# A change to a kernel

A Trainium2 kernel in Tile for eight cores. Each change is traced through the code before it is run; then its result is given, and at the end why.

## The inputs

From the reference program:

~~~python
kernel_name = 'mk_perceiver_d1_seqx_r2_0a805f'
~~~

The reference program's inputs, by name, type and shape, before any split over the cores:

~~~text
x: bfloat16 [64, 32, 512]
ctx_768: bfloat16 [64, 257, 384]
L0_xattn_w_q: bfloat16 [512, 1024]
L0_xattn_w_k: bfloat16 [384, 1024]
L0_xattn_w_v: bfloat16 [384, 1024]
L0_xattn_w_o: bfloat16 [1024, 512]
L0_xattn_b_o: bfloat16 [512]
L0_attn_w_attn: bfloat16 [512, 1536]
L0_attn_w_proj: bfloat16 [512, 512]
L0_attn_decay_raw: bfloat16 [16]
L0_ffn_w1: bfloat16 [512, 2048]
L0_ffn_b1: bfloat16 [2048]
L0_ffn_w2: bfloat16 [2048, 512]
L0_ffn_b2: bfloat16 [512]
~~~

## The kernel

This version passes the check below.

~~~python
import numpy as np
import concourse.tile as tile
from concourse import mybir
from concourse.masks import make_identity
F32 = mybir.dt.float32
BF16 = mybir.dt.bfloat16
FP16 = mybir.dt.float16
I32 = mybir.dt.int32
I16 = mybir.dt.int16
ACT = mybir.ActivationFunctionType
OP = mybir.AluOpType
AX = mybir.AxisListType
E = mybir.EngineType
NB = 8
T = 32
C = 512
DC = 384
KV = 257
H = 16
GROUP = [list(range(8))]
RND = 49152.0
def input_shard_spec():
    eight = ("core_a", "core_b", "hbm")
    return {"x": (eight, None, None), "ctx_768": (eight, None, None)}
def kernel(tc, ins, outs):
    nc = tc.nc
    pe, dve, act, pool, sp = nc.tensor, nc.vector, nc.scalar, nc.gpsimd, nc.sync
    out = outs[0]
    x_d = ins["x"][:, :, :].flatten_outer_dims().rearrange("(n p) c -> p n c", p=128)
    ctx_d = ins["ctx_768"]
    def w_view(name, p=128):
        return ins[name][:, :].rearrange("(k p) n -> p k n", p=p)
    dist = np.maximum(np.arange(T)[:, None] - np.arange(T)[None, :], 0)
    l1p_np = np.tile(np.log1p(dist.astype(np.float32)), (4, 1)).astype(np.float32)
    caus_np = np.tile(np.where(np.arange(T)[None, :] > np.arange(T)[:, None], -1e30, 0.0), (4, 1)).astype(np.float32)
    l1p_d = nc.inline_tensor(l1p_np, name="l1p_tab")
    caus_d = nc.inline_tensor(caus_np, name="caus_tab")
    with (
        tc.tile_pool(name="w", bufs=1) as wp,
        tc.tile_pool(name="a", bufs=1) as ap,
        tc.tile_pool(name="wk", bufs=2) as wk,
        tc.psum_pool(name="ps", bufs=1) as ps,
    ):
        def psS(tag="S"):
            return ps.tile([128, 2, 512], F32, name="psS", tag=tag, bufs=2 if tag == "S" else 1)
        def psT(tag="u"):
            return ps.tile([128, 1024], BF16, name="psT", tag=tag)
        def psM(tag="u"):
            return ps.tile([128, 512], F32, name="psM", tag=tag)
        xb = ap.tile([128, 2, C], BF16, name="xb")
        sp.dma_start(out=xb[:, 0, :], in_=x_d[:, 0, :])
        act.dma_start(out=xb[:, 1, :], in_=x_d[:, 1, :])
        ctxa = ap.tile([128, NB, 2, DC], BF16, name="ctxa", tag="ctxa")
        ctx = [ctxa[:, b, :, :] for b in range(NB)]
        def load_ctx(b):
            sp.dma_start(out=ctx[b], in_=ctx_d[b, 0:256, :].rearrange("(k p) d -> p k d", p=128))
        wqk = [wp.tile([128, 7, 256], BF16, name=f"wqk{r}", tag=f"w1_{r}") for r in range(4)]
        wq = [t[:, 0:4, :] for t in wqk]
        wkk = [t[:, 4:7, :] for t in wqk]
        def load_qk(r):
            sp.dma_start(out=wkk[r], in_=w_view("L0_xattn_w_k")[:, :, r * 256:(r + 1) * 256])
            sp.dma_start(out=wq[r], in_=w_view("L0_xattn_w_q")[:, :, r * 256:(r + 1) * 256])
        ctxl = ap.tile([8, DC], BF16, name="ctxl")
        dr = wp.tile([128, H], BF16, name="dr")
        l1p = wp.tile([128, T], F32, name="l1p")
        caus = wp.tile([128, T], F32, name="caus")
        ctxlb = wp.tile([128, NB, DC], BF16, name="ctxlb", tag="w2")
        load_qk(0)
        act.dma_start(out=ctxl[:], in_=ctx_d[:, 256, :])
        load_ctx(0)
        act.dma_start(out=dr[:], in_=ins["L0_attn_decay_raw"][:].partition_broadcast(128))
        load_ctx(1)
        act.dma_start(out=l1p[:], in_=l1p_d[:, :])
        act.dma_start(out=caus[:], in_=caus_d[:, :])
        load_ctx(2)
        load_ctx(3)
        sp.dma_start(out=ctxlb[:], in_=ctx_d[:, 256, :].partition_broadcast(128))
        load_qk(1)
        load_qk(2)
        load_qk(3)
        wv = wp.tile([128, 3, 1024], BF16, name="wv")
        sp.dma_start(out=wv[:], in_=w_view("L0_xattn_w_v"))
        for b in range(4, NB):
            load_ctx(b)
        bo_b = wp.tile([128, C], BF16, name="bo_b")
        sp.dma_start(out=bo_b[:], in_=ins["L0_xattn_b_o"][:].partition_broadcast(128))
        wo = wp.tile([128, 8, C], BF16, name="wo", tag="wo")
        sp.dma_start(out=wo[:], in_=w_view("L0_xattn_w_o"))
        wa = wp.tile([128, 4, 3 * C], BF16, name="wa", tag="wa")
        sp.dma_start(out=wa[:], in_=w_view("L0_attn_w_attn"))
        wpj = wp.tile([128, 4, C], BF16, name="wpj")
        sp.dma_start(out=wpj[:], in_=w_view("L0_attn_w_proj"))
        ident = wp.tile([128, 128], BF16, name="ident")
        make_identity(nc, ident[:])
        nhalf = wp.tile([128, 2], F32, name="nhalf")
        pool.memset(nhalf[:], -0.5)
        ones = wp.tile([128, 128], BF16, name="ones")
        dve.memset(ones[:], 1.0)
        b2r = wp.tile([128, C], BF16, name="b2r")
        pool.memset(b2r[:], 0.0)
        for g in range(2):
            pw = psM("tu"[g])
            for i in range(22):
                pe.matmul(pw[:, 0:128], ones[:], ones[:], start=True, stop=True)
        def layernorm(src, dstT, col, tag="u", split=False):
            st = wk.tile([128, 6], F32, name="ln_st")
            dve.bn_stats(st[:], src)
            mv = wk.tile([128, 2], F32, name="ln_mv")
            dve.bn_aggr(mv[:], st[:])
            ve = wk.tile([128, 1], F32, name="ln_ve")
            dve.tensor_scalar(ve[:], mv[:, 1:2], 1e-5, None, op0=OP.add)
            rs = wk.tile([128, 1], F32, name="ln_rs")
            pool.tensor_tensor(rs[:], ve[:], nhalf[:, 0:1], op=OP.pow)
            if split:
                yield
            xn = wk.tile([128, C], BF16, name="ln_xn")
            dve.tensor_scalar(xn[:], src, mv[:, 0:1], rs[:, 0:1], op0=OP.subtract, op1=OP.mult)
            yield
            pt = psT(tag)
            for k in range(4):
                pe.transpose(pt[:, k * 128:(k + 1) * 128], xn[:, k * 128:(k + 1) * 128], ident[:])
            (dve.tensor_copy if split else act.copy)(dstT[:, :, col:col + 128], pt[:, 0:512].rearrange("p (k t) -> p k t", k=4))
            yield
        def layernorm2(src, dstT):
            mv = wk.tile([128, 2, 2], F32, name="ln2_mv", bufs=1)
            ve = wk.tile([128, 2], F32, name="ln2_ve", bufs=1)
            rs = wk.tile([128, 2], F32, name="ln2_rs", bufs=1)
            for n in range(2):
                st = wk.tile([128, 6], F32, name="ln_st")
                dve.bn_stats(st[:], src[:, n, :])
                dve.bn_aggr(mv[:, n, :], st[:])
            dve.tensor_scalar(ve[:], mv[:, :, 1], 1e-5, None, op0=OP.add)
            pool.tensor_tensor(rs[:], ve[:], nhalf[:], op=OP.pow)
            for n in range(2):
                xn = wk.tile([128, C], BF16, name="ln_xn")
                dve.tensor_scalar(xn[:], src[:, n, :], mv[:, n, 0:1], rs[:, n:n + 1], op0=OP.subtract, op1=OP.mult)
                pt = psT("tu"[n])
                for k in range(4):
                    pe.transpose(pt[:, k * 128:(k + 1) * 128], xn[:, k * 128:(k + 1) * 128], ident[:])
                dve.tensor_copy(dstT[:, :, n * 128:(n + 1) * 128], pt[:, 0:512].rearrange("p (k t) -> p k t", k=4))
        def run(gen):
            for _ in gen:
                pass
        xnT = ap.tile([128, 4, 256], BF16, name="xnT")
        ctxTa = ap.tile([128, NB, 3, KV], BF16, name="ctxTa", tag="ctxTa")
        ctxT = [ctxTa[:, b, :, :] for b in range(NB)]
        ctxlT = ap.tile([128, 3, NB], BF16, name="ctxlT")
        def prep_last():
            pt = psT()
            for d in range(3):
                pe.transpose(pt[:, d * 8:(d + 1) * 8], ctxl[:, d * 128:(d + 1) * 128], ident[0:8, 0:8])
            dve.tensor_copy(ctxlT[:], pt[:, 0:24].rearrange("p (d b) -> p d b", d=3))
        def prep_ctx(b, tag="t"):
            pt = psT(tag)
            for d in range(3):
                for k in range(2):
                    pe.transpose(pt[:, d * 256 + k * 128:d * 256 + (k + 1) * 128], ctx[b][:, k, d * 128:(d + 1) * 128], ident[:])
            cp = act.copy if b % 2 else dve.tensor_copy
            cp(ctxT[b][:, :, 0:256], pt[:, 0:768].rearrange("p (d k) -> p d k", d=3))
            pool.tensor_copy(ctxT[b][:, :, 256:257], ctxlT[:, :, b:b + 1])
        def sub_ctx(b):
            eng = dve if b < 2 else pool
            eng.tensor_tensor(ctx[b], ctx[b], ctxlb[:, b:b + 1, :].to_broadcast([128, 2, DC]), op=OP.subtract)
        qkT = [ap.tile([128, 3, NB, 128], BF16, name=f"qkT{r}", tag=f"qkT{r}") for r in range(4)]
        pcT = [[ap.tile([128, 3, 4, 128], BF16, name=f"pcT{n}_{r}", tag=f"pcT{n}_{r}") for r in range(4)] for n in range(2)]
        wkTs = {}
        def make_wkT(r):
            wkT = wkTs[r] = wk.tile([128, 2, DC], BF16, name="wkT")
            pt = psT("u")
            for m in range(2):
                for d in range(3):
                    o = m * DC + d * 128
                    pe.transpose(pt[:, o:o + 128], wkk[r][:, d, m * 128:(m + 1) * 128], ident[:])
            dve.tensor_copy(wkT[:], pt[:, 0:768].rearrange("p (m d) -> p m d", m=2))
        def make_qk(r):
            wkT = wkTs[r]
            qT = wk.tile([128, 2, 256], BF16, name="qT")
            pm = psM("t")
            for m in range(2):
                for k in range(4):
                    pe.matmul(pm[:, m * 256:(m + 1) * 256], wq[r][:, k, m * 128:(m + 1) * 128], xnT[:, k, :],
                              start=(k == 0), stop=(k == 3))
            for m in range(2):
                if r == 0 and m == 1:
                    dve.tensor_scalar(qT[:, m, :], pm[:, m * 256:(m + 1) * 256], 0.125, None, op0=OP.mult)
                elif r == 0:
                    act.mul(qT[:, m, :], pm[:, m * 256:(m + 1) * 256], 0.125)
            if r:
                act.mul(qT[:], pm[:].rearrange("p (m t) -> p m t", m=2), 0.125)
            for d in range(3):
                S = psS()
                for m in range(2):
                    for par in range(2):
                        p = slice(64 * par, 64 * par + 64)
                        pe.matmul(S[:, par, m * 256:(m + 1) * 256], wkT[p, m, d * 128:(d + 1) * 128], qT[p, m, :],
                                  start=True, stop=True)
                cp = dve.tensor_copy if d == 1 else act.copy
                cp(qkT[r][:, d, :, :].rearrange("p b (j t) -> p j b t", j=4),
                   S[:].rearrange("p a (m b t) -> p (a m) b t", m=2, b=NB))
        units = [(b0, r) for r in range(4) for b0 in (0, 2)] + [(b0, r) for r in range(4) for b0 in (4, 6)]
        live = {}
        def stage_a(u):
            b0, r = units[u]
            S = psS()
            for i in range(2):
                for d in range(3):
                    pe.matmul(S[:, i, 0:KV], qkT[r][:, d, b0 + i, :], ctxT[b0 + i][:, d, :], start=(d == 0), stop=(d == 2))
            nmx = wk.tile([128, 2], F32, name="nmx", bufs=4)
            dve.tensor_reduce(nmx[:], S[:, :, 0:KV], axis=AX.X, op=OP.max, negate=True)
            P = wk.tile([128, 2, KV + 3], BF16, name="P", bufs=4)
            sm = wk.tile([128, 2], F32, name="sm", bufs=4)
            rsm = wk.tile([128, 2], F32, name="rsm", bufs=4)
            for i in range(2):
                act.activation(P[:, i, 0:KV], S[:, i, 0:KV], ACT.Exp, bias=nmx[:, i:i + 1], accum_out=sm[:, i:i + 1])
            dve.reciprocal(rsm[:], sm[:])
            for i in range(2):
                (dve, pool)[i].tensor_scalar(P[:, i, 0:256], P[:, i, 0:256], rsm[:, i:i + 1], None, op0=OP.mult)
            live[u] = P
        def stage_c(u):
            P = live[u]
            pt = psT("t")
            PT = wk.tile([128, 4, 128], BF16, name="PT", bufs=3)
            for i in range(2):
                for k in range(2):
                    o = (i * 2 + k) * 128
                    pe.transpose(pt[:, o:o + 128], P[:, i, k * 128:(k + 1) * 128], ident[:])
            cp = dve.tensor_copy if u < 12 else act.copy
            cp(PT[:], pt[:, 0:512].rearrange("p (k r) -> p k r", k=4))
            live[u] = PT
        def stage_d(u):
            b0, r = units[u]
            PT = live.pop(u)
            O = psS("O")
            for i in range(2):
                for d in range(3):
                    for k in range(2):
                        pe.matmul(O[:, i, d * 128:(d + 1) * 128], ctx[b0 + i][:, k, d * 128:(d + 1) * 128], PT[:, i * 2 + k, :],
                                  start=(k == 0), stop=(k == 1))
            act.copy(pcT[b0 // 4][r][:, :, b0 % 4:b0 % 4 + 2, :].rearrange("p d b r -> p b d r"),
                     O[:, :, 0:DC].rearrange("p b (d r) -> p b d r", d=3))
        vl = ap.tile([128, 8, NB], F32, name="vl")
        def make_vl():
            pm = psM()
            for i in range(8):
                for d in range(3):
                    pe.matmul(pm[:, i * 8:(i + 1) * 8], wv[:, d, i * 128:(i + 1) * 128], ctxlT[:, d, :], start=(d == 0), stop=(d == 2))
            dve.tensor_copy(vl[:], pm[:, 0:64].rearrange("p (i b) -> p i b", i=8))
        oT = [ap.tile([128, 8, 128], BF16, name=f"oT{n}") for n in range(2)]
        x1 = [ap.tile([128, C], F32, name=f"x1_{n}") for n in range(2)]
        PARTS = ((0, 4), (4, 6), (6, 8))
        def xproj(n, g, pm=None):
            if g == 0:
                pool.tensor_tensor(x1[n][:], xb[:, n, :], bo_b[:], op=OP.add)
            h0, h1 = PARTS[g]
            w = h1 - h0
            pm = psM("u") if pm is None else pm
            for i in range(w):
                hp = h0 + i
                r, m = hp // 2, hp % 2
                for d in range(3):
                    for par in range(2):
                        h = hp * 2 + par
                        o = (par * 2 + m) * T
                        pe.matmul(pm[par * 64:par * 64 + 64, i * 128:(i + 1) * 128], wv[:, d, h * 64:(h + 1) * 64],
                                  pcT[n][r][:, d, :, o:o + T], start=(d == 0), stop=(d == 2))
            dve.tensor_tensor(oT[n][:, h0:h1, :].rearrange("p i (b t) -> p i b t", b=4),
                              pm[:, 0:w * 128].rearrange("p (i b t) -> p i b t", i=w, b=4),
                              vl[:, h0:h1, n * 4:(n + 1) * 4].unsqueeze(3).to_broadcast([128, w, 4, T]), op=OP.add)
        def wo_first(n, pm=None):
            pm = psM("u") if pm is None else pm
            for i in range(4):
                pe.matmul(pm[:], oT[n][:, i, :], wo[:, i, :], start=(i == 0), stop=False)
            return pm
        def wo_last(n, pm):
            for i in range(4, 8):
                pe.matmul(pm[:], oT[n][:, i, :], wo[:, i, :], start=False, stop=(i == 7))
            dve.tensor_tensor(x1[n][:], pm[:], x1[n][:], op=OP.add)
        def late_proj(n, pm):
            xproj(n, 2, psM("t")[:, 0:256])
            yield
            wo_last(n, pm)
            yield
        mask = ap.tile([128, 4, 4, T], F32, name="mask")
        def make_mask():
            ab = ap.tile([128, H], F32, name="dk_ab")
            act.activation(ab[:], dr[:], ACT.Abs)
            ex = ap.tile([128, H], F32, name="dk_ex")
            act.activation(ex[:], ab[:], ACT.Exp, scale=-1.0)
            lg = ap.tile([128, H], F32, name="dk_lg")
            act.activation(lg[:], ex[:], ACT.Ln, bias=1.0)
            mx = ap.tile([128, H], F32, name="dk_mx")
            pool.tensor_scalar(mx[:], dr[:], 0.0, None, op0=OP.max)
            dec = ap.tile([128, H], F32, name="dk_dec")
            pool.tensor_tensor(dec[:], mx[:], lg[:], op=OP.add)
            dperm = dec[:].rearrange("p (q s) -> p s q", s=4)
            for s in range(4):
                pool.tensor_tensor(mask[:, s, :, :], dperm[:, s, :].unsqueeze(2).to_broadcast([128, 4, T]),
                                   l1p[:].unsqueeze(1).to_broadcast([128, 4, T]), op=OP.mult)
            act.activation(mask[:], mask[:], ACT.Ln, bias=1.0)
            for s in range(4):
                pool.tensor_tensor(mask[:, s, :, :], caus[:].unsqueeze(1).to_broadcast([128, 4, T]), mask[:, s, :, :], op=OP.subtract)
        x2 = x1
        SC = float(1.0 / np.sqrt(np.float32(32.0)))
        mhl = ap.tile([128, 2, 4 * 4 * T], BF16, name="mhl")
        def split_mask():
            flat = mask[:].rearrange("p s h k -> p (s h k)")
            pool.tensor_copy(mhl[:, 0, :], flat)
            pool.tensor_tensor(mhl[:, 1, :], flat, mhl[:, 0, :], op=OP.subtract)
        def selfattn(n, fine):
            xT = wk.tile([128, 4, 128], BF16, name="saxT")
            yield from layernorm(x1[n][:], xT, 0, split=fine)
            qk = wk.tile([128, 8, 128], BF16, name="saqk")
            for g in range(2):
                pm = psS("OS"[g])[:, 0, :] if fine else psM() if g == 0 else psS()[:, 0, :]
                for i in range(4):
                    for k in range(4):
                        c0 = (g * 4 + i) * 128
                        pe.matmul(pm[:, i * 128:(i + 1) * 128], wa[:, k, c0:c0 + 128], xT[:, k, :], start=(k == 0), stop=(k == 3))
                if g == 0:
                    dve.tensor_scalar(qk[:, 0:4, :], pm[:, 0:512].rearrange("p (i t) -> p i t", i=4), SC, None, op0=OP.mult)
                elif fine:
                    act.copy(qk[:, 4:6, :], pm[:, 0:256].rearrange("p (i t) -> p i t", i=2))
                    dve.tensor_copy(qk[:, 6:8, :], pm[:, 256:512].rearrange("p (i t) -> p i t", i=2))
                else:
                    act.copy(qk[:, 4:8, :], pm[:, 0:512].rearrange("p (i t) -> p i t", i=4))
                yield
            if fine:
                warm = wk.tile([128, 1], F32, name="sawarm", bufs=1)
                act.activation(warm[:], nhalf[:, 0:1], ACT.Exp)
            sc = wk.tile([128, 4, 4, T], F32, name="sasc")
            pT = wk.tile([128, H * T], BF16, name="sapT")
            hs = [sc[:, s2 * 2:s2 * 2 + 2, :, :].rearrange("p s h k -> p (s h) k") for s2 in range(2)]
            mx = [wk.tile([128, 2, 4], F32, name="samx") for _ in hs]
            ssum = [wk.tile([128, H // 2], F32, name="sasum") for _ in hs]
            rsum = [wk.tile([128, H // 2], F32, name="sarsum") for _ in hs]
            pb = [wk.tile([128, H * T // 2], BF16, name="sapb") for _ in hs]
            def wide8(t):
                return t[:].unsqueeze(2).to_broadcast([128, H // 2, T])
            def value():
                pm = psM()
                for k in range(4):
                    pe.matmul(pm[:, 0:512], xT[:, k, :], wa[:, k, 1024:1536], start=(k == 0), stop=(k == 3))
                V = wk.tile([128, C], BF16, name="saV")
                return pm, V
            if fine:
                pm, V = value()
            Ss = []
            def top(i):
                dve.tensor_reduce(mx[i][:], Ss[i][:, :, 0:128].rearrange("p s (h k) -> p s h k", h=4), axis=AX.X, op=OP.max)
            def less(i):
                dve.tensor_tensor(sc[:, i * 2:i * 2 + 2, :, :], Ss[i][:, :, 0:128].rearrange("p s (h k) -> p s h k", h=4),
                                  mx[i][:].unsqueeze(3).to_broadcast([128, 2, 4, T]), op=OP.subtract)
                act.activation(hs[i], hs[i], ACT.Exp)
            for s2 in range(2):
                S = psS("OS"[s2] if fine else "S")
                Ss.append(S)
                for ss in range(2):
                    for j in range(2):
                        o = (s2 * 2 + ss) * 128
                        pe.matmul(S[:, ss, 0:128], ident[:], mhl[:, j, o:o + 128], start=(j == 0), stop=False)
                if fine and s2 == 0:
                    continue
                for i in ((0, 1) if fine else (s2,)):
                    for hq in range(4):
                        for b in range(4):
                            for ss in range(2):
                                s = i * 2 + ss
                                r = slice(32 * s, 32 * s + 32)
                                cb = slice(32 * b, 32 * b + 32)
                                pe.matmul(Ss[i][cb, ss, hq * 32:(hq + 1) * 32], qk[r, hq, cb], qk[r, 4 + hq, cb], start=False, stop=(hq == 3),
                                          tile_position=(32 * s, 32 * b))
                if not fine:
                    top(s2)
                    less(s2)
                yield
            if fine:
                for i in range(2):
                    top(i)
                for i in range(2):
                    less(i)
            else:
                pm, V = value()
            act.copy(V[:], pm[:, 0:512])
            yield
            for i in range(2):
                dve.tensor_reduce(ssum[i][:], hs[i], axis=AX.X, op=OP.add)
            for i in range(2):
                dve.reciprocal(rsum[i][:], ssum[i][:])
            for i in range(2):
                dve.tensor_tensor(pb[i][:].rearrange("p (h k) -> p h k", h=H // 2), hs[i], wide8(rsum[i]), op=OP.mult)
            for i in range(2):
                dve.transpose(pT[:, i * 256:(i + 1) * 256], pb[i][:])
            yield
            yT = wk.tile([128, 4, 128], BF16, name="sayT")
            for b2 in range(2):
                Y = psS("OS"[b2] if fine else "S")
                for hq in range(4):
                    for s in range(4):
                        for bb in range(2):
                            b = b2 * 2 + bb
                            r = slice(32 * b, 32 * b + 32)
                            h = 4 * hq + s
                            j = 4 * s + hq
                            pe.matmul(Y[32 * s:32 * s + 32, bb, hq * 32:(hq + 1) * 32], V[r, h * 32:(h + 1) * 32],
                                      pT[r, j * 32:(j + 1) * 32], start=True, stop=True, tile_position=(32 * b, 32 * s))
                cp = dve.tensor_copy if fine and b2 else act.copy
                cp(yT[:, :, b2 * 64:(b2 + 1) * 64].rearrange("p h (b q) -> p b h q", b=2),
                   Y[:, :, 0:128].rearrange("p b (h q) -> p b h q", h=4))
                yield
            pm = psM()
            for k in range(4):
                pe.matmul(pm[:], yT[:, k, :], wpj[:, k, :], start=(k == 0), stop=(k == 3))
            dve.tensor_tensor(x2[n][:], pm[:], x1[n][:], op=OP.add)
            yield
        yo = [[ap.tile([128, 256], BF16, name=f"yo{n}_{c}") for c in range(2)] for n in range(2)]
        def ffn(n, sizes, tags, script):
            xT = wk.tile([128, 4, 128], BF16, name="ffxT")
            yield from layernorm(x2[n][:], xT, 0, "tu"[n], split=(n == 1))
            yT = ap.tile([128, 16, 128], BF16, name=f"ffyT{n}", tag=f"qkT{n + 1}")
            po = psM("tu"[n])
            st = {}
            ng = len(sizes)
            starts = [sum(sizes[:g]) for g in range(ng)]
            def up(g):
                w = sizes[g] * 128
                S = psS(tags[g % len(tags)])
                for i in range(sizes[g]):
                    f = starts[g] + i
                    o = S[:, 0, i * 128:(i + 1) * 128]
                    for k in range(4):
                        pe.matmul(o, w1[k][:, f * 128:(f + 1) * 128], xT[:, k, :], start=(k == 0), stop=False)
                    pe.matmul(o, b1r[:, f * 128:(f + 1) * 128], ones[:], start=False, stop=True)
                st[g] = S
            def fixed(g):
                w = sizes[g] * 128
                nn = nbuf[n][:, g % (4 - n), 0:w]
                act.mul(nn, st[g][:, 0, 0:w], 256.0)
                st[g] = [nn]
            def knot(g):
                w = sizes[g] * 128
                nn = st[g][0]
                fb = ap.tile([128, 3, 512], FP16, name="ffn_b", tag=f"pcT{n}_{g % 4}")
                ff, g0, g1 = fb[:, 0, :].bitcast(I16), fb[:, 1, :], fb[:, 2, :]
                kk = kbuf[:, g % 2, 0:w]
                dve.tensor_scalar(kk, nn, -64, None, op0=OP.bitwise_and)
                st[g] = [ff[:, 0:w], g0[:, 0:w], g1[:, 0:w], kk, nn]
            def frac(g):
                ff, g0, g1, kk, nn = st[g]
                dve.tensor_scalar(ff, nn.bitcast(I16)[:, 0::2], 63, None, op0=OP.bitwise_and)
            def gelu(g):
                ff, g0, g1, kk, nn = st[g]
                act.activation(g0, kk, ACT.Gelu, scale=1.0 / 256)
                act.activation(g1, kk, ACT.Gelu, scale=1.0 / 256, bias=0.25)
            slow = (0, 1, 2) if n == 0 else (1, 2)
            def diff(g):
                ff, g0, g1, kk, nn = st[g]
                (pool if g in slow else dve).tensor_tensor(g1, g1, g0, op=OP.subtract)
            def edge(g):
                ff, g0, g1, kk, nn = st[g]
                (pool if g in slow else dve).tensor_tensor(g1, ff, g1, op=OP.mult)
            def total(g):
                ff, g0, g1, kk, nn = st[g]
                dve.scalar_tensor_tensor(g0, g1, 1.0 / 64, g0, op0=OP.mult, op1=OP.add)
            def rnd(g):
                ff, g0, g1, kk, nn = st.pop(g)
                dve.tensor_scalar(yT[:, starts[g]:starts[g] + sizes[g], :].rearrange("p a t -> p (a t)"), g0, RND, RND, op0=OP.add, op1=OP.subtract)
            def down(g):
                if g == 0:
                    pe.matmul(po[:], ones[:], b2r[:], start=True, stop=False)
                for f in range(starts[g], starts[g] + sizes[g]):
                    pe.matmul(po[:], yT[:, f, :], w2[:, f, :], start=False, stop=(g == last and f == starts[g] + sizes[g] - 1))
            last = [int(t[1]) for t in script.split() if t[0] == "d"][-1]
            fns = {"u": up, "M": fixed, "K": knot, "F": frac, "g": gelu, "d": down, "D": diff, "E": edge, "S": total, "R": rnd}
            for token in script.split():
                fns[token[0]](int(token[1]))
                yield
            q = wk.tile([128, C], F32, name="ffq", bufs=1)
            for h in range(2):
                c = slice(h * 256, h * 256 + 256)
                act.activation(q[:, c], po[:, c], ACT.Copy, bias=RND)
                dve.scalar_tensor_tensor(yo[n][h][:], q[:, c], RND, x2[n][:, c], op0=OP.subtract, op1=OP.add)
            yield
        out_v = out[:, :, :].rearrange("(r h b) t c -> h (b t) r c", r=8, h=2)
        def gather(n):
            parts = [every[n][:, h, :, :] for h in range(2)]
            with tc.collective(replica_groups=GROUP, shared_outs=parts, sems=2) as cc:
                incs = [cc.remote_dma_broadcast_einops(parts[h], yo[n][h][:], remote_sem=cc.sems[h], repeat="R p f -> S p R f")
                        for h in range(2)]
                for h in range(2):
                    cc.wait_inc(cc.sems[h], incs[h], acquire=[parts[h]])
            for h in range(2):
                (sp, act)[h if n else 0].dma_start(out=out_v[n][:, :, h * 256:(h + 1) * 256], in_=parts[h])
        make_wkT(0)
        layernorm2(xb, xnT)
        make_mask()
        make_qk(0)
        prep_last()
        prep_ctx(0, "t")
        prep_ctx(1, "u")
        x0 = None
        def chain(*gens):
            for g in gens:
                yield from g
        def step(gen, k=1, ahead=0):
            for _ in range(k):
                if ahead:
                    with tc.high_priority(offset=ahead):
                        end = next(gen, 1) is not None
                else:
                    end = next(gen, 1) is not None
                if end:
                    return False
            return True
        NU = len(units)
        for s in range(NU + 3):
            if s < NU:
                stage_a(s)
            if s == 0:
                prep_ctx(2, "t")
                prep_ctx(3, "u")
            if s % 2 == 0 and s // 2 + 1 < 4:
                make_wkT(s // 2 + 1)
                make_qk(s // 2 + 1)
            if 1 <= s < 5:
                sub_ctx(s - 1)
            if 3 <= s < 7:
                prep_ctx(s + 1, "u")
            if 7 <= s < 11:
                sub_ctx(s - 3)
            if s == 5:
                make_vl()
                split_mask()
            if s == 9:
                w1 = [wp.tile([128, 2048], BF16, name=f"w1_{k}", tag=f"w1_{k}") for k in range(4)]
                for k in range(4):
                    sp.dma_start(out=w1[k][:], in_=ins["L0_ffn_w1"][k * 128:(k + 1) * 128, :])
            if s == 12:
                w2 = wp.tile([128, 16, C], BF16, name="w2", tag="w2")
                sp.dma_start(out=w2[:], in_=w_view("L0_ffn_w2"))
                b1r = ap.tile([128, 2048], BF16, name="b1r", tag="qkT0")
                pool.memset(b1r[:], 0.0)
                sp.dma_start(out=b1r[0:1, :], in_=ins["L0_ffn_b1"][:].unsqueeze(0))
                sp.dma_start(out=b2r[0:1, :], in_=ins["L0_ffn_b2"][:].unsqueeze(0))
            if s == 11:
                x0 = chain(late_proj(0, wo0), selfattn(0, False))
            if x0 is not None:
                step(x0, {11: 2, 12: 2, 13: 0, 14: 2, 15: 4, 16: 3, 17: 0, 18: 0}[s], 300)
            if 0 <= s - 2 < NU:
                stage_c(s - 2)
            if 0 <= s - 3 < NU:
                stage_d(s - 3)
            if s == 8:
                xproj(0, 0)
            if s == 9:
                xproj(0, 1)
            if s == 10:
                wo0 = wo_first(0)
            if s == 15:
                xproj(1, 0)
            if s == 16:
                run(x0)
                nbuf = [ap.tile([128, 4 - n, 512], I32, name=f"nbuf{n}", tag=("ctxTa", "qkT3")[n]) for n in range(2)]
                kbuf = wp.tile([128, 2, 512], I32, name="kbuf")
                f0 = ffn(0, (4, 4, 4, 4), ("S",), "u0 M0 u1 M1 K0 g0 F0 K1 g1 F1 D0 E0 D1 E1 u2 M2 u3 K2 M3 S0 R0 g2 S1 D2 d0 R1 K3 g3 d1 F2 E2 F3 D3 E3 S3 R3 d3 S2 R2 d2")
                late = psS("S")
                wo1 = wo_first(1, late[:, 1, :])
                xproj(1, 1, late[:, 0, 0:256])
            if s == 17:
                step(f0, 2)
                hot = wk.tile([128, 1], F32, name="gelu_hot", bufs=1)
                tc.keep_in_program_order(act.activation(hot[:], nhalf[:, 0:1], ACT.Gelu))
        every = [wp.tile([128, 2, 8, 256], BF16, name="every0", tag="wa"), ap.tile([128, 2, 8, 256], BF16, name="every1", tag="ctxa")]
        def last_proj():
            xproj(1, 2, late[:, 0, 256:512])
            yield
            wo_last(1, wo1)
            yield
        x1g = chain(last_proj(), selfattn(1, True))
        f1 = ffn(1, (2, 4, 4, 4, 2), ("S", "S", "O"), "u0 M0 u1 K0 g0 M1 F0 u2 K1 g1 F1 D1 E1 D0 M2 E0 u3 K2 S0 F2 g2 R0 M3 u4 D2 E2 K3 g3 F3 M4 d0 K4 S1 g4 R1 F4 D3 d1 E3 S2 R2 S3 D4 d2 E4 R3 S4 d3 R4 d4")
        def warm_clock(k):
            pm = psS("O")
            for i in range(k):
                pe.matmul(pm[:, 0, :], ones[:], wo[:, 0, :], start=True, stop=True)
        def script(text):
            for token in text.split():
                if token == "h":
                    act.activation(hot[:], nhalf[:, 0:1], ACT.Gelu)
                elif token[0] == "w":
                    warm_clock(int(token[1:]))
                else:
                    step({"x": x1g, "f": f0, "g": f1}[token[0]], 1, 0 if token[0] == "f" else 600)
        with tc.manual_schedule(engines={E.DVE, E.Activation, E.Pool, E.PE}):
            script("x:a1 x:a2 f:u0 f:M0 x:b1 f:u1 f:M1 x:b2 w1 x:T f:K0 f:g0 f:F0 f:K1 x:c1 x:c2 f:g1 f:F1 f:D0 f:E0 f:D1 f:E1 x:e x:m f:u2 f:M2 h f:u3 x:n f:K2 x:h1 x:h2 f:M3 f:S0 f:R0 f:g2 f:S1 f:D2 x:i w1 f:d0 w2 g:b1 f:R1 f:K3 f:g3 f:d1 g:b2 g:T")
            script("w1 g:u0 f:F2 f:E2 g:M0 f:F3 g:u1 f:D3 g:K0 g:g0 f:E3 g:M1 f:S3 g:F0 g:u2 f:R3 g:K1 g:g1 f:d3 f:S2 g:F1 g:D1 g:E1 f:R2 g:D0 g:M2 g:E0 g:u3 g:K2 g:S0 f:d2 g:F2 g:g2 g:R0 g:M3 g:u4 g:D2 g:E2 g:K3 g:g3 g:F3 g:M4 g:d0 g:K4 g:S1 f:fin")
        gather(0)
        with tc.manual_schedule(engines={E.DVE, E.Activation, E.Pool, E.PE}):
            script("g:g4 g:R1 g:F4 g:D3 g:d1 g:E3 g:S2 g:R2 g:S3 g:D4 g:d2 g:E4 g:R3 g:S4 g:d3 g:R4 g:d4 g:fin")
        gather(1)
~~~

## The check

Each version is built for the chip and then run in the instruction-level simulator with its race detector on. The run must end, and the outputs must be finite and agree with the reference within bounds. A version can fail by a data race, a semaphore race, a deadlock, NaN or inf, wrong values, a read of memory that it has not written, or a refusal by the build. The simulator fills memory that was never written with NaN and refuses most reads of bytes that still belong to an earlier tile. Tile gives a tile its slot at its first write; tiles of one tag take their slots in the order in which the code first writes them, while other ready work may be reordered; a deadlock over slots is found when the kernel is built.

## Change 1, to the kernel above

~~~diff
--- before.py
+++ after.py
@@ -318,11 +318,8 @@
                         pe.matmul(pm[:, i * 128:(i + 1) * 128], wa[:, k, c0:c0 + 128], xT[:, k, :], start=(k == 0), stop=(k == 3))
                 if g == 0:
                     dve.tensor_scalar(qk[:, 0:4, :], pm[:, 0:512].rearrange("p (i t) -> p i t", i=4), SC, None, op0=OP.mult)
-                elif fine:
-                    act.copy(qk[:, 4:6, :], pm[:, 0:256].rearrange("p (i t) -> p i t", i=2))
-                    dve.tensor_copy(qk[:, 6:8, :], pm[:, 256:512].rearrange("p (i t) -> p i t", i=2))
                 else:
-                    act.copy(qk[:, 4:8, :], pm[:, 0:512].rearrange("p (i t) -> p i t", i=4))
+                    (dve.tensor_copy if fine else act.copy)(qk[:, 4:8, :], pm[:, 0:512].rearrange("p (i t) -> p i t", i=4))
                 yield
             if fine:
                 warm = wk.tile([128, 1], F32, name="sawarm", bufs=1)
@@ -342,8 +339,6 @@
                     pe.matmul(pm[:, 0:512], xT[:, k, :], wa[:, k, 1024:1536], start=(k == 0), stop=(k == 3))
                 V = wk.tile([128, C], BF16, name="saV")
                 return pm, V
-            if fine:
-                pm, V = value()
             Ss = []
             def top(i):
                 dve.tensor_reduce(mx[i][:], Ss[i][:, :, 0:128].rearrange("p s (h k) -> p s h k", h=4), axis=AX.X, op=OP.max)
@@ -373,13 +368,12 @@
                     top(s2)
                     less(s2)
                 yield
+            pm, V = value()
             if fine:
                 for i in range(2):
                     top(i)
                 for i in range(2):
                     less(i)
-            else:
-                pm, V = value()
             act.copy(V[:], pm[:, 0:512])
             yield
             for i in range(2):
@@ -451,7 +445,7 @@
                 ff, g0, g1, kk, nn = st[g]
                 act.activation(g0, kk, ACT.Gelu, scale=1.0 / 256)
                 act.activation(g1, kk, ACT.Gelu, scale=1.0 / 256, bias=0.25)
-            slow = (0, 1, 2) if n == 0 else (1, 2)
+            slow = (0, 1, 2) if n == 0 else (1,)
             def diff(g):
                 ff, g0, g1, kk, nn = st[g]
                 (pool if g in slow else dve).tensor_tensor(g1, g1, g0, op=OP.subtract)
@@ -547,7 +541,12 @@
                 step(x0, {11: 2, 12: 2, 13: 0, 14: 2, 15: 4, 16: 3, 17: 0, 18: 0}[s], 300)
             if 0 <= s - 2 < NU:
                 stage_c(s - 2)
-            if 0 <= s - 3 < NU:
+            if s == 18:
+                with tc.high_priority(offset=900):
+                    stage_d(15)
+                wo1 = wo_first(1, late[:, 1, :])
+                xproj(1, 1, late[:, 0, 0:256])
+            elif 0 <= s - 3 < NU:
                 stage_d(s - 3)
             if s == 8:
                 xproj(0, 0)
@@ -563,8 +562,6 @@
                 kbuf = wp.tile([128, 2, 512], I32, name="kbuf")
                 f0 = ffn(0, (4, 4, 4, 4), ("S",), "u0 M0 u1 M1 K0 g0 F0 K1 g1 F1 D0 E0 D1 E1 u2 M2 u3 K2 M3 S0 R0 g2 S1 D2 d0 R1 K3 g3 d1 F2 E2 F3 D3 E3 S3 R3 d3 S2 R2 d2")
                 late = psS("S")
-                wo1 = wo_first(1, late[:, 1, :])
-                xproj(1, 1, late[:, 0, 0:256])
             if s == 17:
                 step(f0, 2)
                 hot = wk.tile([128, 1], F32, name="gelu_hot", bufs=1)
@@ -576,7 +573,7 @@
             wo_last(1, wo1)
             yield
         x1g = chain(last_proj(), selfattn(1, True))
-        f1 = ffn(1, (2, 4, 4, 4, 2), ("S", "S", "O"), "u0 M0 u1 K0 g0 M1 F0 u2 K1 g1 F1 D1 E1 D0 M2 E0 u3 K2 S0 F2 g2 R0 M3 u4 D2 E2 K3 g3 F3 M4 d0 K4 S1 g4 R1 F4 D3 d1 E3 S2 R2 S3 D4 d2 E4 R3 S4 d3 R4 d4")
+        f1 = ffn(1, (2, 4, 4, 4, 2), ("S", "S", "O"), "u0 M0 u1 K0 g0 M1 F0 u2 K1 M2 g1 F1 D1 E1 K2 D0 E0 u3 F2 g2 u4 S0 M3 D2 R0 M4 E2 K3 g3 K4 F3 g4 S2 d0 S1 R2 R1 D3 d2 F4 E3 D4 d1 S3 E4 R3 d3 S4 R4 d4")
         def warm_clock(k):
             pm = psS("O")
             for i in range(k):
@@ -588,11 +585,11 @@
                 elif token[0] == "w":
                     warm_clock(int(token[1:]))
                 else:
-                    step({"x": x1g, "f": f0, "g": f1}[token[0]], 1, 0 if token[0] == "f" else 600)
+                    step({"x": x1g, "f": f0, "g": f1}[token[0]], 1, 600)
         with tc.manual_schedule(engines={E.DVE, E.Activation, E.Pool, E.PE}):
-            script("x:a1 x:a2 f:u0 f:M0 x:b1 f:u1 f:M1 x:b2 w1 x:T f:K0 f:g0 f:F0 f:K1 x:c1 x:c2 f:g1 f:F1 f:D0 f:E0 f:D1 f:E1 x:e x:m f:u2 f:M2 h f:u3 x:n f:K2 x:h1 x:h2 f:M3 f:S0 f:R0 f:g2 f:S1 f:D2 x:i w1 f:d0 w2 g:b1 f:R1 f:K3 f:g3 f:d1 g:b2 g:T")
-            script("w1 g:u0 f:F2 f:E2 g:M0 f:F3 g:u1 f:D3 g:K0 g:g0 f:E3 g:M1 f:S3 g:F0 g:u2 f:R3 g:K1 g:g1 f:d3 f:S2 g:F1 g:D1 g:E1 f:R2 g:D0 g:M2 g:E0 g:u3 g:K2 g:S0 f:d2 g:F2 g:g2 g:R0 g:M3 g:u4 g:D2 g:E2 g:K3 g:g3 g:F3 g:M4 g:d0 g:K4 g:S1 f:fin")
+            script("x:a1 x:a2 f:u0 f:M0 x:b1 f:u1 f:M1 x:b2 w1 x:T f:K0 f:g0 f:F0 f:K1 x:c1 f:g1 x:c2 f:F1 f:D0 f:E0 f:D1 f:E1 x:e x:m f:u2 f:M2 h f:u3 x:n f:K2 x:h1 x:h2 f:M3 f:S0 f:R0 f:g2 f:S1 f:D2 x:i f:d0 g:b1 f:R1 f:K3 f:g3 f:d1 g:b2 g:T")
+            script("w1 g:u0 f:F2 f:E2 g:M0 f:F3 g:u1 f:D3 g:K0 g:g0 f:E3 g:M1 f:S3 g:F0 g:u2 g:K1 f:R3 g:M2 g:g1 f:d3 f:S2 g:F1 g:D1 g:E1 g:K2 g:D0 f:R2 g:E0 g:u3 g:F2 g:g2 g:u4 f:d2 g:S0 g:M3 g:D2 g:R0 g:M4 g:E2 g:K3 f:fin")
         gather(0)
         with tc.manual_schedule(engines={E.DVE, E.Activation, E.Pool, E.PE}):
-            script("g:g4 g:R1 g:F4 g:D3 g:d1 g:E3 g:S2 g:R2 g:S3 g:D4 g:d2 g:E4 g:R3 g:S4 g:d3 g:R4 g:d4 g:fin")
+            script("g:g3 g:K4 g:F3 g:g4 g:S2 g:d0 g:S1 g:R2 g:R1 g:D3 g:d2 g:F4 g:E3 g:D4 g:d1 w1 g:S3 g:E4 g:R3 g:d3 g:S4 g:R4 g:d4 g:fin")
         gather(1)
~~~

### Trace

1. The diff, in order.
 - `selfattn`, group 1 of `qk`: the fine copy of `qk[:, 4:8, :]` becomes one DVE copy of a 512-column PSUM bank, instead of an ACT half and a DVE half.
 - `selfattn`, fine: `value()` (psM tag "u", `saV`) moves from before the score matmuls to after them.
 - `slow` for n=1: g=2 moves its `diff` and `edge` from Pool to DVE.
 - Loop, s=18: `stage_d(15)` runs at priority 900; then `wo_first(1, late[:, 1, :])` and `xproj(1, 1, late[:, 0, 0:256])`, which leave s=16.
 - `f1` script: a new order touching `nbuf1`, `kbuf`, the fb tags `pcT1_*`, PSUM tags S and O, and `po` on "u".
 - `step`: f tokens also get priority 600.
 - Master scripts: the f and g tokens are reordered and warm matmuls move.

2. Do master tokens and generator steps still agree? For f0, `step(f0, 2)` at s=17 consumes the two non-split layernorm yields, so `f:u0` is the third step. The f tokens run u0 M0 u1 M1 K0 g0 F0 K1 g1 ... K3 g3 d1, then F2 E2 F3 D3 E3 S3 R3 d3 S2 R2 d2 fin, which equals f0's unchanged script. For f1, the split layernorm yields three times: b1, b2, T. The second script then carries u0 through K3, the third g3 through d4 and fin, in the order of the new f1 string. x gives a1 a2 b1 b2 T c1 c2 e m n h1 h2 i: 13 tokens for 2 + 3 + 2 + 1 + 1 + 1 + 2 + 1 yields. Every count matches.

3. `late` and s=18. NU=16, so `range(NU + 3)` ends at 18 and the new branch runs with s-3 = 15. `late = psS("S")` is still made at s=16 but is now first written at s=18. Can another S tile take its place between? `stage_a` ends at s=15, x0 is run out before `late`, and `step(f0, 2)` only uses psT "t". At s=17 and s=18 the x0 step count is 0. The next S writer is `f:u0`, after `x:a2` in the fixed order, where `late` is already dead. S slot order is unchanged.

4. Operands of the moved calls. `wo_first(1)` reads `oT[1][:, 0:4]`, written by `xproj(1, 0)` at s=15. `xproj(1, 1)` covers heads pairs 4 and 5, so r=2; pcT[1][2] comes from units 12 and 13, whose `stage_d` runs at s=15 and s=16. `wo1` and `late` exist before `last_proj` is stepped. These reads are all of written bytes.

5. Could `xproj(1, 2)` at `x:a1`, priority 600, overtake the normal-priority `xproj(1, 1)`? Both write bank 0 of `late`, columns 256:512 and 0:256. The Trainium skill's PSUM page says a start clears the written-bits of the whole bank on the touched quadrants, so an interleave between d=0 and d=2 would lose partial sums. The distance is now much shorter than before. However, dependencies are kept per PSUM bank of one tile, and two TensorE accesses to one bank of a tensor keep queue order; `pm[par * 64:par * 64 + 64, ...]` is the same tile, bank and quadrants. The DVE read of the first half is a cross-engine access to that bank and is waited for. Bank 1 holds the open `wo1` group alone, and `wo_last` overlaps it exactly. The order edge closes this.

6. Does priority 900 break tag O? `stage_d(15)` needs the O slot of `stage_d(14)`, released by the latter's `act.copy`, and its PT from `stage_c(15)` at s=17. First writes of one tag follow code order, so a high priority cannot take O ahead of unit 14. Units 14 and 15 write different `b` columns of pcT[1][3]. `x:a1` reads both halves. No cycle appears.

7. Fine `selfattn`, tag by tag. T: psT "u", read by the DVE copy. c1: O, read by DVE. c2: S, now read by DVE alone. e: Ss[0] on O, Ss[1] on S, with the mask matmuls (starting) and then the score matmuls. m: `value()` writes psM "u", free since T; top, less, then `act.copy(V[:], ...)` reads it. i: psM "u" again, after that copy. `pm` is now assigned unconditionally before `act.copy`, in both the fine and coarse paths; in the coarse path it stays directly after the loop. V is read only at h1. The single DVE copy has one PSUM input and a bf16 SBUF output of shape [128, 4, 128], which is legal.

8. S slots through the first script: u0 freed at M0, u1 at M1, so c2 finds one. `f:g1` now precedes `x:c2`, and reads only `kbuf`. u2 is freed at M2; u3 is held until M3 while h2 takes the other slot. Two suffice.

9. f1 reuse. PSUM: u0 S, u1 S, u2 O, u3 S after M0, u4 S after M1. M2 frees O before the late `w1`. `nbuf1[g % 3]`: M3 overwrites slot 0 after K0 and F0; M4 overwrites slot 1 after K1 and F1; M2 has slot 2 to itself. `kbuf[g % 2]`: K2 after g0, K3 after g1, K4 after g2; F reads `nn`, not `kk`, so K4 ahead of F3 is harmless. f0's last reader, `f:g3`, precedes `g:K0`. For fb, g=4 reuses tag `pcT1_0`; its first write is g4, after R0, the last read of g=0. With engines in program order, every release lies earlier than the write that needs it, so no slot cycle.

10. Dataflow of each g in the new order. g=0: D0 E0 S0 R0 d0. g=1: g1 F1 D1 E1, S1, R1, d1. g=2: K2 F2 g2 D2 E2 S2 R2 d2. g=3: K3 g3 F3 D3 E3 S3 R3 d3. g=4: K4 g4 F4 D4 E4 S4 R4 d4. `diff` precedes `edge`, and `ff` is written before `edge`, each time. d0 comes first, so `start=True` with `b2r` still opens the group, and the last d token is d4, so `last` is 4 and the stop falls on f=15. d2 before d1 only alters fp32 summation order.

11. DVE now does D2 and E2 for n=1: fp16 subtract and int16 times fp16, the same form it already takes for g=0, 3 and 4. The shift removes Pool work and adds no shared operand.

12. Warm matmuls: `warm_clock(1)` writes a fresh O tile with no reader. After `x:b2` the O of `stage_d(15)` was copied out; at the start of script two h1's Y was copied; in script three M2 has run. `wo` is never replaced. The `po` group sits in another bank.

13. Gather. `f:fin` is still the last token before `gather(0)`, and `yo[0]` is complete there. `every0` replaces `wa`, whose last reader, the `value()` of x:m, is in script one. `every1` replaces `ctxa`, last read by `stage_d(15)`. No semaphore of the collective changes. How the builder places those triggers against the third block is not shown, but the program position is the same.

14. Weighing: no token mismatch, stale slot or broken group was found. The riskiest new access is `xproj(1, 2)` starting in bank 0 of `late` soon after `xproj(1, 1)`; the same-bank dependency on the tile keeps it behind. The remaining doubt is priority 900 against the slot order, which code-order first writes settle. The forecast is a pass.

Verdict before the run: it passes the check (chance of passing: 86 in 100).

### Result

The version passed the check.

## Why change 1 passed

A near version read memory that it had not written, or went out of bounds:

~~~text
concourse.bass_interp.WorkerFailure: Worker process crashed during simulation: 1 (exit code 1), 2 (exit code 1), 3 (exit code 1), 4 (exit code 1), 5 (exit code 1), 6 (exit code 1), 7 (exit code 1), 8 (exit code 1)
Worker 1 raised RuntimeError: Attempt to read data for sbuf tensor ffn_b_2011 (id: 222) accessed memory that's potentially conflicting with
- pcT1_1_219 (line 165, id: 38)
(The other workers' errors are in this exception's `raised`, and on stderr.)
~~~

From that version to this one (the hunks that bear on the fault; 2 others are left out):

~~~diff
--- before.py
+++ after.py
@@ -577,5 +574,5 @@
             yield
         x1g = chain(last_proj(), selfattn(1, True))
-        f1 = ffn(1, (2, 4, 4, 4, 2), ("S", "S", "O"), "u0 M0 u1 K0 g0 M1 F0 u2 K1 M2 g1 D1 E1 K2 D0 F1 E0 u3 F2 g2 S0 M3 R0 u4 D2 E2 K3 g3 F3 S1 M4 d0 R1 D3 K4 g4 d1 E3 S2 F4 R2 d2 S3 D4 R3 E4 d3 S4 R4 d4")
+        f1 = ffn(1, (2, 4, 4, 4, 2), ("S", "S", "O"), "u0 M0 u1 K0 g0 M1 F0 u2 K1 M2 g1 F1 D1 E1 K2 D0 E0 u3 F2 g2 u4 S0 M3 D2 R0 M4 E2 K3 g3 K4 F3 g4 S2 d0 S1 R2 R1 D3 d2 F4 E3 D4 d1 S3 E4 R3 d3 S4 R4 d4")
         def warm_clock(k):
             pm = psS("O")
@@ -589,10 +586,10 @@
                     warm_clock(int(token[1:]))
                 else:
-                    step({"x": x1g, "f": f0, "g": f1}[token[0]], 1, 0 if token[0] == "f" else 600)
+                    step({"x": x1g, "f": f0, "g": f1}[token[0]], 1, 600)
         with tc.manual_schedule(engines={E.DVE, E.Activation, E.Pool, E.PE}):
-            script("x:a1 x:a2 f:u0 f:M0 x:b1 f:u1 f:M1 x:b2 w1 x:T f:K0 f:g0 f:F0 f:K1 x:c1 f:g1 x:c2 f:F1 f:D0 f:E0 f:D1 f:E1 x:e x:m f:u2 f:M2 h f:u3 x:n f:K2 x:h1 x:h2 w2 f:M3 f:S0 f:R0 f:g2 f:S1 f:D2 x:i f:d0 g:b1 f:R1 f:K3 f:g3 f:d1 g:b2 g:T")
-            script("w1 g:u0 f:F2 f:E2 g:M0 f:F3 g:u1 f:D3 g:K0 g:g0 f:E3 g:M1 f:S3 g:F0 g:u2 g:K1 f:R3 g:M2 g:g1 f:d3 f:S2 g:D1 g:E1 g:K2 f:R2 g:D0 g:F1 g:E0 g:u3 g:F2 g:g2 f:d2 g:S0 g:M3 g:R0 g:u4 g:D2 g:E2 g:K3 f:fin")
+            script("x:a1 x:a2 f:u0 f:M0 x:b1 f:u1 f:M1 x:b2 w1 x:T f:K0 f:g0 f:F0 f:K1 x:c1 f:g1 x:c2 f:F1 f:D0 f:E0 f:D1 f:E1 x:e x:m f:u2 f:M2 h f:u3 x:n f:K2 x:h1 x:h2 f:M3 f:S0 f:R0 f:g2 f:S1 f:D2 x:i f:d0 g:b1 f:R1 f:K3 f:g3 f:d1 g:b2 g:T")
+            script("w1 g:u0 f:F2 f:E2 g:M0 f:F3 g:u1 f:D3 g:K0 g:g0 f:E3 g:M1 f:S3 g:F0 g:u2 g:K1 f:R3 g:M2 g:g1 f:d3 f:S2 g:F1 g:D1 g:E1 g:K2 g:D0 f:R2 g:E0 g:u3 g:F2 g:g2 g:u4 f:d2 g:S0 g:M3 g:D2 g:R0 g:M4 g:E2 g:K3 f:fin")
         gather(0)
         with tc.manual_schedule(engines={E.DVE, E.Activation, E.Pool, E.PE}):
-            script("g:g3 g:F3 g:S1 g:M4 g:d0 g:R1 w3 g:D3 g:K4 g:g4 g:d1 g:E3 w2 g:S2 g:F4 g:R2 g:d2 g:S3 g:D4 g:R3 g:E4 g:d3 g:S4 g:R4 g:d4 g:fin")
+            script("g:g3 g:K4 g:F3 g:g4 g:S2 g:d0 g:S1 g:R2 g:R1 g:D3 g:d2 g:F4 g:E3 g:D4 g:d1 w1 g:S3 g:E4 g:R3 g:d3 g:S4 g:R4 g:d4 g:fin")
         gather(1)
~~~

The easiest break lies in the reordered `f1` script, because a group's three strips of `fb` are first written by two different tokens. `gelu` writes `g0` and `g1`; only `frac` writes `ff`; `edge` reads `ff` in `tensor_tensor(g1, ff, g1, op=OP.mult)`. So F must precede E in every group. Here the string has "g1 F1 D1 E1" and the master script "g:F1 g:D1 g:E1"; F0, F2, F3 and F4 likewise precede their E.

The near version had "g1 D1 E1 K2 D0 F1 E0", and "g:D1 g:E1 g:K2 f:R2 g:D0 g:F1" in the master script. Its tile takes its slot at `g1`, but E1 then reads `ff` while those bytes are still those of the earlier tile. The message names `ffn_b` against `pcT1_1`, and tag `f"pcT{n}_{g % 4}"` gives that name only for n=1, g=1 among the five groups. F1, traced after the read, cannot supply it.

The deciding rule comes from the code (who writes `ff`) and the check's stated refusal of a read of an earlier tile's bytes.

On a chip. No chip run of this version is shown, and a pass in the simulator leaves that open.

The trace in hindsight. Step 10 decided it: it lists "g1 F1 D1 E1" and states that "`ff` is written before `edge`, each time", which is exactly what the near version lacked. Steps 2 and 9 support it: the yields recount to 13, the slots `g % 3` and `g % 2` recount correctly, and g=4 takes `pcT1_0` after R0. One sentence of step 7 is false: "V is read only at h1". The `Y` matmuls of both `b2` turns read `V`, so h2 reads it too; both come after the copy at m, and nothing turns on it.

Step 5's order does not need an edge between the two TensorE groups, which get queue order only: the DVE read of `xproj(1, 1)` shares bank 0 with both groups from another engine, so it waits for the first group and the second waits for it. Step 6 rests on the check's stated rule that first writes of one tag follow code order. The pass agrees with both, in the simulator only. Step 13 left the placement of the collective's triggers open; the pass settles that no race was reported there.

To carry over. When a script of tokens is reordered and several tokens fill different strips of one reused tile, check for each group that the token writing every strip precedes the first token reading it; the tile having its slot does not mean that all its strips are written.
